# A change to a kernel

A Trainium2 kernel in Tile. Each change is traced through the code before it is run; then its result is given, and at the end why.

## The reference

~~~python
import numpy as np
import jax
import jax.numpy as jnp
def _softmax(x, axis=-1):
    return jax.nn.softmax(x, axis=axis)
def _gelu(x):
    return jax.nn.gelu(x, approximate=True)
def _silu(x):
    return jax.nn.silu(x)
def _sigmoid(x):
    return jax.nn.sigmoid(x)
def _layernorm(x, axis=-1, eps=1e-5):
    m = jnp.mean(x, axis=axis, keepdims=True)
    v = jnp.var(x, axis=axis, keepdims=True)
    return (x - m) / jnp.sqrt(v + eps)
def _scatter_add(tgt, idx, src, axis=0):
    return tgt.at[idx].add(src)
def _segment_sum(src, seg, n):
    return jax.ops.segment_sum(src, seg, n)
kernel_name = 'mk_conv_preact_d1_conv_nchw512_2eafdf'
def setup_inputs(seed: int = 0):
    np.random.seed(seed)
    _w = jnp.asarray
    def _rec_inputs():
        import jax
        import jax.numpy as jnp
        _gk = jax.random.key(seed)
        x = -0.0002928 + 1 * jax.random.normal(jax.random.fold_in(_gk, 1), (8, 512, 32, 32), jnp.float32)
        return x
    x = _rec_inputs()
    def _L0_conv_setup():
        import jax, jax.numpy as jnp
        import numpy as np
        B, C1, C2, N, F, HEADS, E = (8, 512, 512, 2, 32, 4, 0.5)
        C = int(C2 * E)
        HD = C // HEADS
        BN_EPS = 0.001
        def conv2d(x, w, pad):
            return jax.lax.conv_general_dilated(x, w, (1, 1), [(pad, pad), (pad, pad)], dimension_numbers=('NCHW', 'OIHW', 'NCHW'))
        def bn_eval(x, p):
            g, b, m, v = p
            s = (g / jnp.sqrt(v + BN_EPS))[:, None, None]
            return (x - m[:, None, None]) * s + b[:, None, None]
        def cbs(x, w, p, pad):
            return jax.nn.silu(bn_eval(conv2d(x, w, pad), p))
        def bot_attention(x, qkv_w, rw, rh):
            b, c, h, w = x.shape
            hw = h * w
            qkv = conv2d(x, qkv_w, 0).reshape(b, 3, HEADS, HD, hw)
            q, k, v = (qkv[:, 0], qkv[:, 1], qkv[:, 2])
            r = (rw + rh).reshape(1, HEADS, HD, hw)
            logits = jnp.einsum('bhdi,bhdj->bhij', q, k + r) * HD ** (-0.5)
            a = jax.nn.softmax(logits, axis=-1)
            out = jnp.einsum('bhij,bhdj->bhdi', a, v)
            return out.reshape(b, c, h, w)
        key = jax.random.key(seed)
        ks = iter(jax.random.split(key, 32))
        def nrm(shape, s=0.05):
            return jax.random.normal(next(ks), shape, jnp.float32) * s
        def bnp(cc):
            return jnp.stack([1.0 + 0.1 * jax.random.normal(next(ks), (cc,), jnp.float32), 0.1 * jax.random.normal(next(ks), (cc,), jnp.float32), 0.1 * jax.random.normal(next(ks), (cc,), jnp.float32), 0.5 + jax.random.uniform(next(ks), (cc,), jnp.float32)])
        return {'x': jax.random.normal(next(ks), (B, C1, F, F), jnp.float32), 'cv1_w': nrm((2 * C, C1, 1, 1)), 'cv1_bn': bnp(2 * C), 'cv2_w': nrm((C2, (2 + N) * C, 1, 1)), 'cv2_bn': bnp(C2), 'm_cv1_w': nrm((N, C, C, 3, 3)), 'm_cv1_bn': jnp.stack([bnp(C) for _ in range(N)]), 'm_qkv_w': nrm((N, 3 * C, C, 1, 1)), 'm_rw': jax.random.normal(next(ks), (N, 1, HEADS, HD, 1, F), jnp.float32), 'm_rh': jax.random.normal(next(ks), (N, 1, HEADS, HD, F, 1), jnp.float32), 'm_cv2_w': nrm((N, C, C, 1, 1)), 'm_cv2_bn': jnp.stack([bnp(C) for _ in range(N)])}
    _L0_conv_all = _L0_conv_setup()
    _L0_conv_in = {k: v for k, v in _L0_conv_all.items() if k in ('cv1_w', 'cv1_bn', 'cv2_w', 'cv2_bn', 'm_cv1_w', 'm_cv1_bn', 'm_qkv_w', 'm_rw', 'm_rh', 'm_cv2_w', 'm_cv2_bn', )}
    del _L0_conv_all
    return {
        "x": x,
        "L0_conv_cv1_w": _L0_conv_in["cv1_w"],
        "L0_conv_cv1_bn": _L0_conv_in["cv1_bn"],
        "L0_conv_cv2_w": _L0_conv_in["cv2_w"],
        "L0_conv_cv2_bn": _L0_conv_in["cv2_bn"],
        "L0_conv_m_cv1_w": _L0_conv_in["m_cv1_w"],
        "L0_conv_m_cv1_bn": _L0_conv_in["m_cv1_bn"],
        "L0_conv_m_qkv_w": _L0_conv_in["m_qkv_w"],
        "L0_conv_m_rw": _L0_conv_in["m_rw"],
        "L0_conv_m_rh": _L0_conv_in["m_rh"],
        "L0_conv_m_cv2_w": _L0_conv_in["m_cv2_w"],
        "L0_conv_m_cv2_bn": _L0_conv_in["m_cv2_bn"],
    }
def reference(x, L0_conv_cv1_w, L0_conv_cv1_bn, L0_conv_cv2_w, L0_conv_cv2_bn, L0_conv_m_cv1_w, L0_conv_m_cv1_bn, L0_conv_m_qkv_w, L0_conv_m_rw, L0_conv_m_rh, L0_conv_m_cv2_w, L0_conv_m_cv2_bn):
    import jax
    import jax.numpy as jnp
    def _L0_conv_ref(x, cv1_w, cv1_bn, cv2_w, cv2_bn, m_cv1_w, m_cv1_bn, m_qkv_w, m_rw, m_rh, m_cv2_w, m_cv2_bn):
        import jax, jax.numpy as jnp
        import numpy as np
        B, C1, C2, N, F, HEADS, E = (8, 512, 512, 2, 32, 4, 0.5)
        C = int(C2 * E)
        HD = C // HEADS
        BN_EPS = 0.001
        def conv2d(x, w, pad):
            return jax.lax.conv_general_dilated(x, w, (1, 1), [(pad, pad), (pad, pad)], dimension_numbers=('NCHW', 'OIHW', 'NCHW'))
        def bn_eval(x, p):
            g, b, m, v = p
            s = (g / jnp.sqrt(v + BN_EPS))[:, None, None]
            return (x - m[:, None, None]) * s + b[:, None, None]
        def cbs(x, w, p, pad):
            return jax.nn.silu(bn_eval(conv2d(x, w, pad), p))
        def bot_attention(x, qkv_w, rw, rh):
            b, c, h, w = x.shape
            hw = h * w
            qkv = conv2d(x, qkv_w, 0).reshape(b, 3, HEADS, HD, hw)
            q, k, v = (qkv[:, 0], qkv[:, 1], qkv[:, 2])
            r = (rw + rh).reshape(1, HEADS, HD, hw)
            logits = jnp.einsum('bhdi,bhdj->bhij', q, k + r) * HD ** (-0.5)
            a = jax.nn.softmax(logits, axis=-1)
            out = jnp.einsum('bhij,bhdj->bhdi', a, v)
            return out.reshape(b, c, h, w)
        t = cbs(x, cv1_w, cv1_bn, 0)
        ys = [t[:, :C], t[:, C:]]
        for i in range(N):
            yi = ys[-1]
            z = cbs(yi, m_cv1_w[i], m_cv1_bn[i], 1)
            z = bot_attention(z, m_qkv_w[i], m_rw[i], m_rh[i])
            z = jax.nn.silu(bn_eval(conv2d(z, m_cv2_w[i], 0), m_cv2_bn[i]))
            ys.append(yi + z)
        return cbs(jnp.concatenate(ys, axis=1), cv2_w, cv2_bn, 0)
    def _gn(v, G=32, eps=1e-5):
        B_, C_, H_, W_ = v.shape
        g = v.reshape(B_, G, C_ // G, H_, W_)
        m = jnp.mean(g, axis=(2, 3, 4), keepdims=True)
        s = jnp.var(g, axis=(2, 3, 4), keepdims=True)
        return ((g - m) / jnp.sqrt(s + eps)).reshape(v.shape)
    def _ln_c(v, eps=1e-6):
        m = jnp.mean(v, axis=1, keepdims=True)
        s = jnp.var(v, axis=1, keepdims=True)
        return (v - m) / jnp.sqrt(s + eps)
    def _ln_t(v, eps=1e-5):
        m = jnp.mean(v, axis=-1, keepdims=True)
        s = jnp.var(v, axis=-1, keepdims=True)
        return (v - m) / jnp.sqrt(s + eps)
    def _to_tokens(v):
        B_, C_, H_, W_ = v.shape
        return v.reshape(B_, C_, H_ * W_).transpose(0, 2, 1)
    def _from_tokens(t, like):
        B_, C_, H_, W_ = like.shape
        return t.transpose(0, 2, 1).reshape(B_, C_, H_, W_)
    x = x + _L0_conv_ref(_gn(x), L0_conv_cv1_w, L0_conv_cv1_bn, L0_conv_cv2_w, L0_conv_cv2_bn, L0_conv_m_cv1_w, L0_conv_m_cv1_bn, L0_conv_m_qkv_w, L0_conv_m_rw, L0_conv_m_rh, L0_conv_m_cv2_w, L0_conv_m_cv2_bn)
    return x
~~~

## The kernel

This version passes the check below. Parts that the changes do not touch are left out, as marked.

~~~python
from contextlib import ExitStack, nullcontext
from types import SimpleNamespace
import concourse.bass as bass
import concourse.tile as tile
from concourse import mybir
from concourse._compat import with_exitstack
from concourse.bass import ts
from concourse.masks import make_identity
F32 = mybir.dt.float32
I32 = mybir.dt.int32
AF = mybir.ActivationFunctionType
ALU = mybir.AluOpType
# ... lines 13 to 19 left out
HD = 64
# ... lines 21 to 38 left out
):
# ... lines 40 to 42 left out
    N, C = m_cv1_w.shape[:2]
    F = m_rw.shape[2]
    NX = C1 // P
# ... lines 46 to 49 left out
    NH = HW // HALF
    ROWS = HALF // F
    SCALE = HD**-0.5
    NT = F // 4
    TILES = NT * NT
    G = 2
    NP = B // G
    NI = 3
    CPS = ((0, 5), (1, 2), (3, 4))
    RING = 10
    NG = NM * NH
    KB, CO = (2 + N) * NM // 2, C2 // 2
    assert B % G == 0 and NP >= 2 and N == 2
    const = ctx.enter_context(tc.tile_pool(name="const", bufs=1))
# ... lines 64 to 66 left out
    def load_x(pool, b, c, bufs):
        xt = pool.tile([P, HW], F32, tag="x", name="x", bufs=bufs)
        src = x[b, ts(c, P), :] if isinstance(b, int) else x[bass.ds(b, 1), ts(c, P), :][0]
        nc.sync.dma_start(xt, src)
        return xt
# ... lines 72 to 79 left out
    Y1, Y2 = ypad[:G], ypad[G:]
# ... lines 81 to 92 left out
    xs = [load_x(act, 0, c, NX) for c in range(NX // 2)]
# ... lines 94 to 102 left out
    NBN = 2 * NM + 2 * N * NM + NO
# ... lines 104 to 107 left out
        at = bn_at
# ... lines 109 to 113 left out
    bn_m2 = [bn_slot(m_cv2_bn[n], NM) for n in range(N)]
# ... lines 115 to 158 left out
    def make_sq(n, tiles, sums):
        blocks = [[t.rearrange("p (w c o) -> p c w o", w=3, c=NM)[:, o] for t in tiles] for o in range(NM)]
        last = sums_of(blocks, sums)
# ... lines 162 to 206 left out
    def loader(key):
        kind = key[0]
        if kind == "u":
            _, n, oc, i, cp = key
            w = ring([P, NM, 2, 2, P], "u")
            nc.sync.dma_start(w, u_dram[n][oc][i][cp])
        elif kind == "sq":
            _, n, _, j = key
# ... lines 215 to 230 left out
    def feed(keys):
        for key in keys:
            if key not in fed:
                fed[key] = loader(key)
# ... lines 235 to 237 left out
    def units(n):
        return [("u", n, oc, i, cp) for oc in range(NM) for i in range(NI) for cp in (1, 2, 0)]
# ... lines 240 to 243 left out
        for j, (at, size) in enumerate(SQ):
# ... lines 245 to 265 left out
    sh = const.tile([P, NBN], F32, name="sh")
    bh = const.tile([P, NBN], F32, name="bh")
    rstd = const.tile([P, NBN], F32, name="rstd")
    u_dram = [
        [
            [[tc.dram_tile([P, NM, 2, 2, P], F32, name=f"u{n}{oc}{i}{cp}") for cp in range(3)] for i in range(NI)]
# ... lines 272 to 275 left out
    v_dram = [[tc.dram_tile([P, 2, 2 * P], F32, name=f"v{i}{cp}") for cp in range(3)] for i in range(NI)]
# ... lines 277 to 279 left out
    def make_u(n, oc, k, area, full=None):
# ... lines 281 to 283 left out
        for i in (2, 0, 1):
            if i == 0:
                tt(mid[:, 1], g0, g2, ALU.add)
                tt(mid[:, 0], mid[:, 1], g1, ALU.add)
                last = tt(mid[:, 1], mid[:, 1], g1, ALU.subtract)
            elif i == 1:
                stt(mid[:, 1], g2, 4.0, g0, ALU.mult, ALU.add)
                stt(mid[:, 0], g1, 2.0, mid[:, 1], ALU.mult, ALU.add)
                last = stt(mid[:, 1], g1, -2.0, mid[:, 1], ALU.mult, ALU.add)
            rows = raw[:, 0::2] if i == 2 else mid
            c0, c1, c2 = (rows[:, :, c] for c in range(3))
            if full:
                us = [full[i, cp][:, k] for cp in range(3)]
            else:
                us = [ring([P, 2, 2, P], "u_new") for cp in range(3)]
            (u0, u5), (u1, u2), (u3, u4) = ((u[:, :, 0], u[:, :, 1]) for u in us)
            if i < 2:
                yield last
            nc.scalar.activation(u0, c0, AF.Identity, scale=0.25)
# ... lines 303 to 308 left out
            last = stt(u4, c1, -2.0, u4, ALU.mult, ALU.add)
            if not full or k == NM - 1:
                for cp in range(3):
                    dst = u_dram[n][oc][i][cp]
                    nc.gpsimd.dma_start(dst if full else dst[:, k], full[i, cp] if full else us[cp])
            yield last
# ... lines 315 to 333 left out
        a = ap.rearrange("p (h w) -> p h w", w=F) if len(ap.shape) == 2 else ap
        return bass.AP(tensor=a.tensor, offset=a[:, :, 3:].offset, ap=[a.ap[0], a.ap[1], [-1, 4], [4, NT]])
    def inner(yp, c, half):
        return yp[:, 1 + half * ROWS : 1 + (half + 1) * ROWS, c, :]
    def side(yp, half):
# ... lines 339 to 346 stand in the diff
            return ps_big.tile([P, 2, HALF], F32, tag="big", name="p_ps")
        def conv1x1(w_of, rhs_of, nk, ks=None, ps=None, ends=None, by_half=False):
            if ps is None:
                ps = ps_big.tile([P, NH, HALF], F32, tag="big", name="ps")
# ... lines 351 to 353 left out
            for k, half in sorted(order, key=lambda a: a[1]) if by_half else order:
                last_product[0] = nc.tensor.matmul(
# ... lines 356 to 358 left out
        def tiles_in(yp, put, is_=(0, 1, 2), ec=None):
# ... lines 360 to 369 left out
            for i in is_:
# ... lines 371 to 407 left out
                v05, v12, v34 = (put(i, cp) for cp in range(3))
# ... lines 409 to 416 left out
                last = tt(v12[:, 1], a, b, ALU.subtract)
            return last
        def conv3x3(n, vs, u_of, z, groups=G, summed=None):
# ... lines 420 to 426 left out
            for oc in range(NM):
                dst = z[:, oc].rearrange("p g x -> p (g x)").rearrange("p (t r w) -> p r t w", r=4, w=F)
                for i in range(NI):
                    us = u_of(oc, i)
# ... lines 431 to 503 left out
        def over_groups(ps, src):
            for h in range(2):
                r = slice(h * HD, (h + 1) * HD)
                ins = nc.tensor.matmul(ps[r], gmat[r, r], src[r], start=True, stop=True)
            return ins
        def gn_mean(mv, n=NX, pool=ps_big, tag="big"):
# ... lines 510 to 518 left out
        def gn_rstd(dev, n=NX, pool=ps_big, tag="big"):
            ps = pool.tile([P, n], F32, tag=tag, name="gv_ps")
            ins = over_groups(ps, dev)
            gr = small.tile([P, n], F32, tag="gr", name="gr")
            read = nc.vector.tensor_scalar(gr, ps, GN_EPS, None, ALU.add)
            nc.gpsimd.tensor_tensor(gr, gr, mhalf[:, :n], ALU.pow)
            return gr, ins, read
        def stats_by_act(mv, xts):
            n = len(xts)
            total = small.tile([P, n], F32, tag="gr", name="total")
            mean = small.tile([P, n], F32, tag="gm", name="mean")
            square = small.tile([P, n], F32, tag="dev", name="square")
            def each(func, to, **kw):
                for c in range(n):
                    bias = {k: v[:, c : c + 1] for k, v in kw.items()}
                    junk = act.tile([P, HW], F32, tag="acc", name="junk", bufs=2)
                    nc.scalar.activation(junk, xts[c], func, accum_out=to[:, c : c + 1], **bias)
            each(AF.Identity, total)
            nc.vector.tensor_scalar(mean, total, -1.0 / HW, None, ALU.mult)
            each(AF.Square, square, bias=mean)
            nc.vector.tensor_scalar(mv[:, :, 0], total, 1.0 / HW, None, ALU.mult)
            nc.vector.tensor_scalar(mv[:, :, 1], square, 1.0 / HW, None, ALU.mult)
        def group_norm_part(xts, by_act=False):
            n = len(xts)
            mv = small.tile([P, n, 2], F32, tag="mv", name="mv", bufs=2)
            if by_act:
                stats_by_act(mv, xts)
            else:
                for c in range(n):
                    gn_stats(mv, c, xts[c])
# ... lines 549 to 551 left out
            gr, multiplied, read = gn_rstd(dev, n, ps_av, "av")
            shift = small.tile([P, n], F32, tag="dev", name="shift")
            nc.gpsimd.tensor_tensor(shift, gm, gr, ALU.mult)
            shifted = nc.gpsimd.tensor_scalar(shift, shift, -1.0, None, ALU.mult)
            for c in range(n):
                for half in range(NH):
                    part = xts[c][:, ts(half, HALF)]
                    applied = nc.scalar.activation(
                        part, part, AF.Identity, scale=gr[:, c : c + 1], bias=shift[:, c : c + 1]
                    )
            yield multiplied, read, applied, shifted
        def group_norm(xts):
            mv = small.tile([P, NX, 2], F32, tag="mv", name="mv", bufs=2)
            for c in range(NX):
                gn_stats(mv, c, xts[c])
                yield
            gm, dev, _ = gn_mean(mv)
            yield
            gr, _, _ = gn_rstd(dev)
            shift = small.tile([P, NX], F32, tag="dev", name="shift")
            nc.gpsimd.tensor_tensor(shift, gm, gr, ALU.mult)
# ... lines 573 to 579 stand in the diff
            kr = act.tile([P, NM, HW], F32, tag="k", name="kr")
            vT = act.tile([P, NJ, C], F32, tag="v", name="vT")
            def qk(c):
                for which in (1, 0):
                    o = which * C + c * P
# ... lines 585 to 587 left out
                    for half in range(NH):
# ... lines 589 to 591 left out
                        dst = img(kr[:, c, ts(half, HALF)])
                        rw = rw_sb[:, n, c, :].unsqueeze(1).to_broadcast([P, ROWS, F])
                        rh = rh_sb[:, n, c, ts(half, ROWS)].unsqueeze(2).to_broadcast([P, ROWS, F])
                        nc.vector.tensor_tensor(dst, img(ps[:, half, :]), rw, ALU.add)
                        nc.vector.tensor_tensor(dst, dst, rh, ALU.add)
# ... lines 597 to 613 left out
        def first_sum(z):
            t = act.tile([P, 2, HALF], F32, tag="pt", name="t_z", bufs=n_pt)
            nc.vector.tensor_tensor(t[:, 0], z[:, 0, ts(1, HALF)], z[:, 0, ts(0, HALF)], ALU.subtract)
            return t
        def project_strassen(n, z, w, t, early=None, middle=None):
# ... lines 619 to 622 left out
            def kept(name):
                a = act.tile([P, 2, HALF], F32, tag="pt", name=name, bufs=n_pt)
# ... lines 625 to 643 left out
            for c in range(NM):
                rs.append(act.tile([P, HW], F32, tag="pt", name="r_in", bufs=n_pt))
                nc.sync.dma_start(rs[c], r_dram[n][c])
            def add_r(c, half, src=None):
                dst = kr[:, c, ts(half, HALF)]
                return tt(dst, dst if src is None else src, rs[c][:, ts(half, HALF)], ALU.add)
# ... lines 650 to 652 left out
            t34 = act.tile([P, 2, HALF], F32, tag="pt", name="t_z", bufs=n_pt)
# ... lines 654 to 664 left out
            q0, _, v0 = places(0, 0)
# ... lines 666 to 692 left out
            with tc.issue_after(freed.ins):
                tt(v3, v2, v_of(m5_v), ALU.add)
                last = tt(v2, v2, v_of(ps_v[:, 0]), ALU.subtract)
            with tc.issue_after(last.ins):
                tt(k1, k1, u[:, 1], ALU.add)
                last = add_r(0, 1)
            with tc.issue_after(last.ins):
# ... lines 700 to 705 left out
        def attention_fast(qkv, ao, at, behind, at_once=False):
            q, kr, vT, later = qkv
            behind.get(-1, lambda: None)()
# ... lines 709 to 713 left out
            def logits(pair):
# ... lines 715 to 717 left out
                for i, (_, j) in enumerate(pair):
                    pt = act.tile([P, 2, HALF], F32, tag="pt", name="pt", bufs=n_pt)
                    pts[pair[0]].append(pt)
                    ps = ps_big.tile([P, 2, HALF], F32, tag="big", name="l_ps")
                    for hd in range(2):
                        r = slice(hd * HD, (hd + 1) * HD)
                        for kh in range(2):
                            o = j * P + kh * HD
                            nc.tensor.matmul(
# ... lines 727 to 733 stand in the diff
                if j0 == 0 and g == 1:
                    accs[g] = None
                    return exp
                return add_up(pair)
            def add_up(pair):
                g, j0 = pair[0]
                pt = pts[pair[0]]
                if j0 == 0:
                    accs[g] = act.tile([P, 2, HALF], F32, tag="acc", name="acc", bufs=2)
                    return nc.vector.tensor_tensor(accs[g], pt[0], pt[1], ALU.add)
                for i in range(PAIR):
                    ins = nc.vector.tensor_tensor(accs[g], accs[g], pt[i], ALU.add)
                return ins
            def times_v(pair):
                g, j0 = pair[0]
                c, half = groups[g]
                pt = pts.pop(pair[0])
                if j0 == 0:
                    avs[g] = ps_av.tile([P, 2, HALF], F32, tag="av", name="av_ps")
                for i, (_, j) in enumerate(pair):
                    for kh in range(2):
                        r = slice(kh * HD, (kh + 1) * HD)
                        for hd in range(2):
                            o = c * P + hd * HD
                            nc.tensor.matmul(
                                avs[g][hd * HD : (hd + 1) * HD, kh, :], vT[r, j, o : o + HD],
                                pt[i][r, hd, :], start=(j == 0), stop=(j == NJ - 1),
                            )
                if j0 + PAIR == NJ:
                    av = avs.pop(g)
                    dst = ao[:, c, ts(half, HALF)]
                    nc.scalar.copy(dst, av[:, 0])
                    evicted[0] = nc.vector.tensor_tensor(dst, av[:, 1], dst, ALU.add)
# ... lines 767 to 781 left out
            def last_sums(g):
# ... lines 783 to 792 left out
                rows = [act.tile([P, HALF], F32, tag="h", name="s_row", bufs=2) for _ in range(2)]
# ... lines 794 to 816 left out
            def scale(g, rs):
                c, half = groups[g]
                dst = ao[:, c, ts(half, HALF)]
# ... lines 820 to 846 left out
            if not at_once:
                with tc.issue_after(added.ins):
                    scale(g - 1, rss.pop(g - 1))
                return SimpleNamespace(
                    sums=lambda: s_drams.update({g: sums(g)}),
                    spread=lambda: rss.update({g: spread(g, s_drams[g])}),
                    scale=lambda: scale(g, rss.pop(g)),
# ... lines 854 to 863 left out
        def attention_general(n, z):
# ... lines 865 to 871 left out
            for c in range(NM):
                for ib in range(NIB):
                    sums = small.tile([P, NIC, 2], F32, tag="sums", name="sums")
                    pts = [act.tile([P, NJ, IB], F32, tag="gpt", name="gpt", bufs=2) for _ in range(2)]
                    for ic in range(NIC):
                        i0 = ib * IB + ic * P
                        for hd in range(2):
# ... lines 879 to 888 left out
                            nc.vector.tensor_scalar(nm, nm, SCALE, None, ALU.mult)
                            e = act.tile([P, HW], F32, tag="x", name="e", bufs=NX)
                            nc.scalar.activation(
                                e, flat, AF.Exp, bias=nm, scale=SCALE, accum_out=sums[:, ic, hd : hd + 1]
# ... lines 893 to 919 left out
        def cv1_products(w_of, xts, oc, ks=range(NX), ps=None):
            return conv1x1(
                lambda k: w_of(k)[:, ts(oc, P)], lambda k, half: xts[k][:, ts(half, HALF)], NX, ks, ps, (0, NX - 1)
            )
        def cv1(w_of, xts, y0s, y1, ocs, begun={}):
            for oc in ocs:
                ks = range(NX // 2 if oc in begun else 0, NX)
                ps = cv1_products(w_of, xts, oc, ks, begun.get(oc))
                for half in range(NH):
                    dst = y0s[half][:, oc, :] if oc < NM else inner(y1, oc - NM, half)
                    silu(planes(dst), natural(ps[:, half, :]), bn_cv1 + oc)
        def m2(n, ao, yi, dst_of):
            pss = [ps_big.tile([P, NH, HALF], F32, tag="big", name="m2_ps") for _ in range(NM)]
            for half in range(NH):
                for oc in range(NM):
                    for k in range(NM):
                        nc.tensor.matmul(
                            pss[oc][:, half, :], m2_sb[:, n, k, ts(oc, P)], ao[:, k, ts(half, HALF)],
                            start=(k == 0), stop=(k == NM - 1),
                        )
# ... lines 940 to 946 stand in the diff
            return conv1x1(lambda k: w_of(k)[:, ts(oc, P)], rhs_of, (2 + N) * NM, ks, ps, ends, by_half)
        def product(ps, w, rhs, parts=(0, 1), onto=False, outs=(0, 1)):
            for part in parts:
                for o in outs:
# ... lines 951 to 957 left out
        def strassen(b, ws, top, tags, tile_of):
# ... lines 959 to 986 left out
            def finish(i, src):
                o, half = blocks[i]
                for at in range(2):
                    t = act.tile([P, HALF], F32, tag="t", name="c_out", bufs=4)
                    silu(from_planes(t), by_slot(src[:, at, :]), bn_cv2 + 2 * o + at)
# ... lines 992 to 1023 left out
        def strassen_cv1(w, xts, y0s, y1, t_tile):
            b11, b12, b21, b22 = (
                [xts[2 * i + c][:, ts(half, HALF)] for c in range(2)] for i in range(2) for half in range(NH)
# ... lines 1027 to 1041 left out
            def to(dst, ps):
                if len(dst.shape) == 3:
                    nc.scalar.copy(planes(dst.rearrange("p c f -> p (c f)")), natural(ps.rearrange("p c f -> p (c f)")))
                    return dst
                for c in range(2):
                    nc.scalar.copy(planes(dst[:, c]), natural(ps[:, c]))
                return dst
# ... lines 1049 to 1052 left out
            def go_on():
                to(y0_2, product(w["s4"], b22))
                ps = product(w["12"], b21, kept["ps"])
                for oc in range(NM):
                    silu(planes(y0s[0][:, oc, :]), natural(ps[:, oc, :]), bn_cv1 + oc)
            def sums():
                kept["t"] = t1, t2, t3, t4 = [t_tile() for _ in range(4)]
# ... lines 1060 to 1065 left out
            def rest(i):
                t = [kept["t"][i][:, c] for c in range(2)]
                ps = product(w[("s1", "s2", "s3", "22")[i]], t)
                if i < 2:
                    kept[("m5", "m6")[i]] = to(spare("x", NX), ps)
# ... lines 1071 to 1073 left out
                tt(kept["m1"], kept["m6"], kept["m1"], ALU.add)
                tt(y0_2, y0_2, kept["m1"], ALU.add)
                tt(y0_2, y0_2, kept["m5"], ALU.add)
            def add_y1():
                tt(y1_2, y1_2, img2(kept["m1"]), ALU.add)
# ... lines 1079 to 1085 stand in the diff
                return last
            return begin, go_on, sums, rest, add_y0, add_y1, finish
        def cv2_part(w_of, rhs_of, oc, tag):
            ps = cv2_products(w_of, rhs_of, oc, range(2 * NM), ends=(0, 2 * NM - 1))
            part = act.tile([P, HW], F32, tag=tag, name="part")
# ... lines 1091 to 1093 left out
        def cv2(b, w_of, rhs_of, parts=None):
# ... lines 1095 to 1108 left out
            for _ in range(4):
                residual()
            done = 0
            for oc in range(NO):
                ks = range(2 * NM if parts else 0, (2 + N) * NM)
                ps = cv2_products(w_of, rhs_of, oc, ks, ends=(ks[0], ks[-1]), by_half=oc == NO - 1)
                for n, size in enumerate(sizes(oc)):
                    _, at, _ = places[done]
                    final = parts and oc == NO - 1
                    t = act.tile([P, HALF], F32, tag=("h", "h", "rs")[n] if final else "h", name="t", bufs=4 if final and n == 2 else 2)[:, :size]
                    src = ps[:, at // HALF, at % HALF : at % HALF + size]
                    if parts:
                        part = parts[oc][:, at : at + size]
                        nc.vector.tensor_tensor(part, src, part, ALU.add)
                        src = part
                    silu(from_planes(t), by_slot(src), bn_cv2 + oc)
# ... lines 1125 to 1130 left out
    small = fast.enter_context(tc.tile_pool(name="small", bufs=4))
    ps_big = fast.enter_context(tc.tile_pool(name="ps_big", bufs=3, space=PSUM))
    ps_av = fast.enter_context(tc.tile_pool(name="ps_av", bufs=1, space=PSUM))
# ... lines 1134 to 1139 left out
        for half in range(NH):
            nc.gpsimd.dma_start(y0_dram[b][half], y0s[half])
        nc.gpsimd.dma_start(y1_dram[b], inside(y1))
    def load_tops(b, y1=None):
        y0s = [act.tile([P, NM, HALF], F32, tag="x", name="y0_in", bufs=NX) for _ in range(NH)]
        for half in range(NH):
# ... lines 1146 to 1148 left out
        y1s = [act.tile([P, ROWS, NM, F], F32, tag="x", name="y1_in", bufs=NX) for _ in range(NH)]
        for half in range(NH):
            nc.sync.dma_start(y1s[half].rearrange("p h c w -> p (h c w)"), y1_dram[b][:, ts(half, NM * HALF)])
        return [[img2(y0s[half]), y1s[half].rearrange("p h c w -> p c h w")] for half in range(NH)]
    def v_units():
        vs = {}
        for i in range(NI):
            if i == 2:
                both = act.tile([P, 2, 2, G, 2 * P], F32, tag="v", name="v_in")
            for cp in range(3):
                if i < 2:
                    vs[i, cp] = act.tile([P, 2, G, 2 * P], F32, tag="pt", name="v_in", bufs=6)
                elif cp < 2:
                    vs[i, cp] = both[:, cp]
                else:
                    vs[i, cp] = act.tile([P, 2, G, 2 * P], F32, tag="x", name="v_in", bufs=NX)
        return vs
    def putter(vs, g):
        return lambda i, cp: vs[i, cp][:, :, g]
    Y0S, Y1S = range(NM), range(NM, 2 * NM)
    Y_ORDER = [*Y1S, *Y0S]
    loaded = s.table_of(AF.Silu)
# ... lines 1171 to 1173 left out
    _, _, (_, read, _, _) = s.group_norm_part(xs[: NX // 2])
    norm = s.group_norm_part(xs[NX // 2 :])
    chunk = make_u(0, 1, 0, areas[0, 1, 0])
    with tc.issue_after(read.ins):
        with tc.issue_after(loaded.ins):
            for _ in range(2):
                made = next(chunk)
        next(norm)
    with tc.issue_after(made.ins):
        for _ in range(3):
            made = next(chunk)
    begun = {}
    def begin(oc, ks):
        begun[oc] = s.cv1_products(w1_of, xs, oc, ks, begun.get(oc))
        return s.last_product[0]
    first = begin(Y_ORDER[0], [0])
    with tc.issue_after(first.ins), tc.issue_after(made.ins):
        averaged = next(norm)
    with tc.issue_after(averaged.ins):
# ... lines 1193 to 1196 left out
    with tc.issue_after(first.ins):
        multiplied, _, applied, shifted = next(norm)
    with tc.issue_after(multiplied.ins):
        begin(Y_ORDER[1], [1])
        begin(Y_ORDER[2], range(NX // 2))
    with tc.issue_after(made.ins), tc.issue_after(shifted.ins):
# ... lines 1203 to 1205 left out
        for _ in range(2):
            made = next(chunk)
    with tc.issue_after(made.ins):
        nc.vector.tensor_tensor(sh, bnp[:, :, 0], rstd, ALU.mult)
        nc.vector.tensor_tensor(bh, bnp[:, :, 2], sh, ALU.mult)
        nc.vector.tensor_tensor(bh, bnp[:, :, 1], bh, ALU.subtract)
        for at in bn_m1:
            last = nc.vector.tensor_scalar(sh[:, at : at + NM], sh[:, at : at + NM], 1 / 36, None, ALU.mult)
    with tc.issue_after(last.ins), tc.issue_after(applied.ins):
        norm = s.group_norm_part(xs_second, by_act=True)
        next(norm)
# ... lines 1217 to 1219 left out
    with tc.issue_after(made.ins):
        averaged = next(norm)
        multiplied, _, applied, shifted = next(norm)
    with tc.issue_after(averaged.ins):
        for i in (2, 0, 1):
            for cp in range(3):
                first_units[i, cp] = ring([P, NM, 2, 2, P], "u_new")
# ... lines 1227 to 1230 left out
    s.cv1(w1_of, xs, y0s, Y1[0], Y_ORDER, begun)
    keep_y(0, y0s, Y1[0])
    for n in range(N):
        load_m2(n)
    rooms = [inside(yp) for yp in Y2]
# ... lines 1236 to 1239 left out
        for room in rooms for j in range(2)
    ]
    y0s = new_y0()
    s.cv1(w1_of, xs_second, y0s, Y1[1], Y_ORDER)
    keep_y(1, y0s, Y1[1])
# ... lines 1245 to 1252 stand in the diff
        fed["u", 0, 0, i, cp] = u
    for p in range(NP):
        ia, ib = G * p, G * p + 1
        more = p + 1 < NP
        direct = p == 0
        at_of = lambda b, n: (b * N + n) * NM * NH
        def u_of(n):
            return lambda oc, i: [take(("u", n, oc, i, cp)) for cp in range(3)]
        def new_z():
            return act.tile([P, NM, G, HW], F32, tag="z", name="z")
        def t_pt():
            return act.tile([P, NM, HALF], F32, tag="pt", name="t_x", bufs=6)
# ... lines 1265 to 1271 left out
        def next_cv1(which, xts, y1, b):
            y0s = new_y0()
            nothing = lambda: None
            if direct:
                ws = [take(("w1", which, j)) for j in range(2)]
                one = lambda oc: s.cv1(lambda k: ws[k // 2][:, k % 2], xts, y0s, y1, [oc])
# ... lines 1278 to 1282 left out
            f = s.strassen_cv1(take_blocks("sw", None, which, SW_NAMES), xts, y0s, y1, t_qk)
# ... lines 1284 to 1289 left out
        feed(units(0) + sqs(0, 0))
        z = new_z()
        t = s.conv3x3(0, vs, u_of(0), z, summed=z[:, :, 0])
        xs = norm = None
        if more:
            xs = [load_x(act, ia + 2, c, NX) for c in range(NX)]
            norm = s.group_norm(xs)
            feed(cv1_keys(0))
        feed(sqs(0, 1))
# ... lines 1299 to 1302 left out
        def filters(keys):
            for oc, k, at in keys:
                yield from make_u(1, oc, k, load_raw(1, oc, k, Y2[at]))
        def step_norm():
            next(norm, None) if norm else None
        def step_u():
            next(more_u, None)
        def begin_cv1(which, y1, b):
            def run():
                nonlocal nxt
                if more:
# ... lines 1314 to 1334 stand in the diff
            q_sums = [act.tile([P, 2, 3, P], F32, tag=tag, name="sq_new") for tag in ("p1", "p2")]
            before = behind[3, 2]
            behind[3, 2] = lambda: (before(), make_sq(1, q_tiles, [t[:, j] for t in q_sums for j in range(2)]))
        end = s.attention_fast(qkv, z[:, :, 0], at_of(ia, 0), behind)
        for made in more_u:
            pass
        v_new = {}
        def put_away(i, cp):
            v_new[i, cp] = t = act.tile([P, 2, 2 * P], F32, tag="t", name="v_new", bufs=4)
            return t
        def store(i):
            for cp in range(3):
                nc.gpsimd.dma_start(v_dram[i][cp], v_new.pop((i, cp)))
# ... lines 1348 to 1350 left out
        def m2_a():
            return s.m2(0, z[:, :, 0], Y1[0], lambda oc, half: inner(Y2[0], oc, half))
        if more and not direct:
# ... lines 1354 to 1360 left out
            end.scale()
            last = m2_a()
            for i in range(2, 4):
                nxt.rest(i)
            with tc.issue_after(last.ins):
                t = s.first_sum(z[:, :, 1])
# ... lines 1367 to 1376 stand in the diff
        else:
            t = s.first_sum(z[:, :, 1])
            if more:
                nxt.go_on()
            def middle():
                end.spread()
                end.scale()
                m2_a()
                if more:
# ... lines 1386 to 1410 stand in the diff
            def run():
# ... lines 1412 to 1419 stand in the diff
            tops = load_tops(ib, Y1[1])
            top_w = [take(("w2", j)) for j in range(2)]
            w2_top = lambda k: top_w[k // 2][:, k % 2]
            ys = {0: tops}
# ... lines 1424 to 1428 left out
            behind[NG] = parts_of([0])
            behind[NG + 1] = parts_of([1])
        end = s.attention_fast(qkv, z[:, :, 1], at_of(ib, 0), behind, at_once=True)
        for made in more_u:
# ... lines 1433 to 1448 stand in the diff
        feed(units(1) + sqs(1, 0))
        z = new_z()
        t = s.conv3x3(1, vs, u_of(1), z, summed=z[:, :, 0])
        feed(sqs(1, 1))
# ... lines 1453 to 1457 left out
        behind = {NG: start_b}
        if more:
            behind |= {(1, 1): nxt.adds, (2, 1): nxt.adds2}
        if p == 0:
            halves = load_halves()
            behind[1] = lambda: make_sw(halves)
        end = s.attention_fast(qkv, z[:, :, 0], at_of(ia, 1), behind)
        if more:
            y3a = [held("p3"), held("p4")]
        else:
            y3a = [act.tile([P, NM, HALF], F32, tag="x", name="y_half", bufs=NX) for _ in range(NH)]
        def middle():
            end.spread()
            end.scale()
            s.m2(1, z[:, :, 0], Y2[0], lambda oc, half: img(y3a[half][:, oc, :]))
# ... lines 1473 to 1480 stand in the diff
        ws = sums1 = None
        if p == 0:
            ws = {name: load_ws(name) for name in ("21", "22", "11", "12")}
            new, sums1, sums2 = make_ws(ws)
            ws |= new
            w_of = lambda name: ws[name]
        else:
            feed([("ws", p, name) for name in WS_NAMES])
# ... lines 1489 to 1493 left out
        if more:
            feed(units(0)[:3])
        top = load_tops(ia, None if more else Y1[0])
# ... lines 1497 to 1503 left out
        if more:
# ... lines 1505 to 1507 left out
        a1, a1_more, a2, a3 = s.strassen(ia, w_of, top, tags_a, tile_of)
        behind = {NG: a1}
        if p == 0:
            behind |= {0: sums1, 1: sums2}
        end = s.attention_fast(qkv, z[:, :, 1], at_of(ib, 1), behind)
# ... lines 1513 to 1517 left out
        end.scale()
        last = s.m2(1, z[:, :, 1], Y2[1], lambda oc, half: img(y3b[:, half, oc, :]))
        a3([[side(Y2[0], half), img2(y3a[half])] for half in range(NH)])
        bottom = [[side(Y2[1], half), img2(y3b[:, half])] for half in range(NH)]
        if more:
# ... lines 1523 to 1527 left out
            vs = v_units()
            ecs = [{}, {}]
            for g in range(G):
                s.tiles_in(Y1[g], putter(vs, g), [0, 1], ecs[g])
            b3(bottom)
            feed(units(0))
            for g in range(G):
                s.tiles_in(Y1[g], putter(vs, g), [2], ecs[g])
# ... lines 1536 to 1553 left out
    with tc.If(held_all < P):
        with ExitStack() as gs:
            g_act = gs.enter_context(tc.tile_pool(name="g_act", bufs=1))
# ... lines 1557 to 1562 left out
            with tc.For_i(0, B, 1) as b:
                xts = [load_x(g_act, b, c, NX) for c in range(NX)]
# ... lines 1565 to 1597 left out
def _laid_out(inputs):
    import numpy as np
    a = {k.removeprefix("L0_conv_"): np.asarray(v) for k, v in inputs.items()}
    b, c1, f, _ = a["x"].shape
# ... lines 1602 to 1634 left out
~~~

## The check

Each version is built for the chip and then run in the instruction-level simulator with its race detector on. The run must end, and the outputs must be finite and agree with the reference within bounds. A version can fail by a data race, a semaphore race, a deadlock, NaN or inf, wrong values, a read of memory that it has not written, or a refusal by the build. The simulator fills memory that was never written with NaN and refuses most reads of bytes that still belong to an earlier tile. Tile gives a tile its slot at its first write; tiles of one tag take their slots in the order in which the code first writes them, while other ready work may be reordered; a deadlock over slots is found when the kernel is built. The race detector takes semaphore waits and drains, with what follows from them, as order. Queue order serves between TensorE's matmuls and transposes, except in the row-tile case below; on another engine it does not order a compute instruction's write after an earlier compute instruction's read, whatever the distance. It also counts as data races, when nothing orders them, two engines on one PSUM bank and 32-partition quadrant, reads included; two matmuls from different row tiles of one tiling mode into one bank and quadrant; and two Pool instructions in which different Q7 cores both read or both write the same 16 partitions, the cores being counted from each operand's start partition. A wait on an engine's compute instruction covers its earlier compute instructions. Most reads of SBUF or PSUM bytes last written under another tensor's name are refused, padding included.

## Change 1, to the kernel above

~~~diff
--- before.py
+++ after.py
@@ -339,8 +339,14 @@
         return yp[:, 1 + half * ROWS : 1 + (half + 1) * ROWS].rearrange("p h c w -> p c h w")
     def stages(act, small, ps_big, ps_av, n_pt):
         def silu(dst, src, k):
-            return nc.scalar.activation(dst, src, AF.Silu, scale=sh[:, k : k + 1], bias=bh[:, k : k + 1])
-        silu_in, last_product = [], [None]
+            silued[0] = nc.scalar.activation(
+                dst, src, AF.Silu, scale=sh[:, k : k + 1], bias=bh[:, k : k + 1]
+            )
+            return silued[0]
+        silu_in, last_product, silued, last_exp, m2_silu = [], [None], [None], [None], [None]
+        def exp_table():
+            with tc.issue_after(silued[0].ins):
+                table_of(AF.Exp)
         def table_of(func):
             return nc.scalar.activation(spare, zero, func)
         def big():
@@ -573,7 +579,10 @@
             nc.gpsimd.tensor_scalar(shift, shift, -1.0, None, ALU.mult)
             yield
             for c in range(NX):
-                nc.scalar.activation(xts[c], xts[c], AF.Identity, scale=gr[:, c : c + 1], bias=shift[:, c : c + 1])
+                with tc.issue_after(last_exp[0].ins) if last_exp[0] else nullcontext():
+                    nc.scalar.activation(
+                        xts[c], xts[c], AF.Identity, scale=gr[:, c : c + 1], bias=shift[:, c : c + 1]
+                    )
                 yield
         def project(n, z, w):
             q = act.tile([P, NM, HW], F32, tag="q", name="q")
@@ -727,7 +736,7 @@
                                 ps[kh * HD : (kh + 1) * HD, hd, :], kr[r, c, o : o + HD],
                                 q[r, c, ts(half, HALF)], start=True, stop=True,
                             )
-                    exp = nc.scalar.activation(pt, ps, AF.Exp, scale=SCALE)
+                    last_exp[0] = exp = nc.scalar.activation(pt, ps, AF.Exp, scale=SCALE)
                 if pair is pairs[-1]:
                     with tc.issue_after(exp.ins):
                         silu_in.append(table_of(AF.Silu))
@@ -940,7 +949,7 @@
             for half in range(NH):
                 for oc in range(NM):
                     t = act.tile([P, HALF], F32, tag="t", name="t", bufs=4)
-                    silu(t, pss[oc][:, half, :], bn_m2[n] + oc)
+                    m2_silu[0] = silu(t, pss[oc][:, half, :], bn_m2[n] + oc)
                     last = nc.vector.tensor_tensor(dst_of(oc, half), img(t), inner(yi, oc, half), ALU.add)
             return last
         def cv2_products(w_of, rhs_of, oc, ks, ps=None, ends=None, by_half=False):
@@ -1079,7 +1088,7 @@
                 tt(y1_1, y1_2, y1_1, ALU.subtract)
                 return tt(y1_2, y1_2, img2(kept["m5"]), ALU.add)
             def finish():
-                with tc.issue_after(silu_in[-1].ins):
+                with tc.issue_after(silu_in[-1].ins), tc.issue_after(m2_silu[0].ins):
                     for dst, bn in ((y1_1, bn_cv1 + NM), (y1_2, bn_cv1 + NM), (y0_2, bn_cv1)):
                         for oc in range(NM):
                             last = silu(dst[:, oc], dst[:, oc], bn + oc)
@@ -1245,8 +1254,9 @@
     vs = v_units()
     with tc.issue_after(made.ins):
         ecs = [{}, {}]
-        for g, i in ((0, 0), (0, 1), (1, 0), (1, 1), (0, 2), (1, 2)):
-            last = s.tiles_in(Y1[g], putter(vs, g), [i], ecs[g])
+        for i in range(NI):
+            for g in range(G):
+                last = s.tiles_in(Y1[g], putter(vs, g), [i], ecs[g])
     with tc.issue_after(last.ins):
         make_sq(0, tiles, sums)
     for (i, cp), u in first_units.items():
@@ -1314,21 +1324,22 @@
                     nxt = next_cv1(which, xs, y1, b)
                     nxt.begin()
             return run
-        def hooks(norms, every=1, extra={}):
+        def hooks(norms, us=(), extra={}):
             calls = {}
             for g in range(NG):
                 for at in range(4):
                     key = (g, at) if at else g
                     calls[key] = [step_norm] if key in norms else []
-                    if (4 * g + at) % every == 0:
+                    if 4 * g + at in us:
                         calls[key].append(step_u)
                     if key in extra:
                         calls[key].append(extra[key])
             return {key: (lambda fs: lambda: [f() for f in fs])(fs) for key, fs in calls.items()}
-        NORMS = ((0, 3), (1, 1), (1, 3), (2, 1), (2, 2), (2, 3), 3, (3, 1), (3, 2), (3, 3))
+        NORM_A = ((0, 2), (0, 3), (1, 1), (1, 2), (1, 3), 2, (2, 1), (2, 2), (2, 3), 3)
+        NORM_B = ((0, 2), (0, 3), (1, 2), (1, 3), 2, (2, 1), (2, 2), (2, 3))
         if p == 0:
             more_u = filters([(0, 0, 0)])
-        behind = hooks(NORMS, 2) | {NG: begin_cv1(0, Y1[0], ia + 2)}
+        behind = hooks(NORM_A, range(0, 16, 2)) | {NG: begin_cv1(0, Y1[0], ia + 2)}
         if p == 0:
             q_tiles = [act.tile([P, 3 * C], F32, tag=tag, name="qkv_raw") for tag in ("p3", "p4")]
             load_qkv(1, q_tiles)
@@ -1367,10 +1378,7 @@
                 nxt.adds2()
             nxt.finish()
             nxt.keep()
-            with tc.issue_after(s.silu_in[-1].ins):
-                s.table_of(AF.Exp)
-            xs = [load_x(act, ia + 3, c, NX) for c in range(NX)]
-            norm = s.group_norm(xs)
+            s.exp_table()
             feed(cv1_keys(1))
             feed(units(1)[:6])
             qkv = s.project_strassen(0, z[:, :, 1], take_blocks("sq", 0, 1, SQ_NAMES), t)
@@ -1386,25 +1394,29 @@
                     for i in range(2, 4):
                         nxt.rest(i)
                     nxt.keep()
-                with tc.issue_after(s.silu_in[-1].ins):
-                    s.table_of(AF.Exp)
+                s.exp_table()
             if not more:
                 feed(units(1)[:6])
             qkv = s.project_strassen(
                 0, z[:, :, 1], take_blocks("sq", 0, 1, SQ_NAMES), t, early=end.sums, middle=middle
             )
-            norm = None
-            if more:
+            if p == 0:
                 make_r(1, load_r(1))
-                for _ in range(12):
-                    step_u()
-                xs = [load_x(act, ia + 3, c, NX) for c in range(NX)]
-                norm = s.group_norm(xs)
                 feed(cv1_keys(1))
                 feed(units(1)[:6])
         def tiles_later(i):
             s.tiles_in(Y2[0], put_away, [i], ec)
             store(i)
+        norm = None
+        if p == 0:
+            for _ in range(16):
+                step_u()
+        tiles_later(1)
+        if more:
+            xs = [load_x(act, ia + 3, c, NX) for c in range(NX)]
+            norm = s.group_norm(xs)
+            for _ in range(2):
+                step_norm()
         parts = {}
         ys = {}
         def parts_of(ocs):
@@ -1412,8 +1424,7 @@
                 for oc in ocs:
                     parts[oc] = s.cv2_part(w2_top, rhs_direct, oc, f"p{oc + 1}")
             return run
-        extra = {i: (lambda i: lambda: tiles_later(i))(i) for i in range(NI)}
-        behind = hooks(NORMS, 1, {(0, 2): extra[0], (1, 2): extra[1], (2, 2): extra[2]}) | {
+        behind = hooks(NORM_B, range(8, 16), {1: lambda: tiles_later(2)}) | {
             NG: begin_cv1(1, Y1[1], ia + 3), NG + 1: lambda: nxt.go_on()
         }
         if not more:
@@ -1433,16 +1444,17 @@
             pass
         if more:
             nxt.sums()
+        vs = v_units()
+        for i in range(1, NI):
+            for cp in range(3):
+                nc.sync.dma_start(vs[i, cp][:, :, 0], v_dram[i][cp])
+        s.tiles_in(Y2[0], putter(vs, 0), [0])
         last = s.m2(0, z[:, :, 1], Y1[1], lambda oc, half: inner(Y2[1], oc, half))
         if more:
             for i in range(4):
                 nxt.rest(i)
         else:
             parts_of([2, 3])()
-        vs = v_units()
-        for i in range(NI):
-            for cp in range(3):
-                nc.sync.dma_start(vs[i, cp][:, :, 0], v_dram[i][cp])
         with tc.issue_after(last.ins):
             s.tiles_in(Y2[1], putter(vs, 1))
             end.check()
@@ -1473,8 +1485,7 @@
             if more:
                 nxt.finish()
                 nxt.keep()
-            with tc.issue_after(s.silu_in[-1].ins):
-                s.table_of(AF.Exp)
+            s.exp_table()
         qkv = s.project_strassen(
             1, z[:, :, 1], take_blocks("sq", 1, 1, SQ_NAMES), t, early=end.sums, middle=middle
         )
~~~

### Trace

1. Hunks in order.
   - `silu` stores `silued[0]`; `exp_table()` puts an Exp table load behind the last silu.
   - `group_norm`'s applies are put behind `last_exp[0]`; `last_exp` is set in `logits`.
   - `m2` records `m2_silu[0]`, and the Strassen `finish` waits on it too.
   - Start-up `tiles_in` order over (g, i) changes.
   - `hooks` takes a set of step indices, with `NORM_A` and `NORM_B`.
   - The Exp load, `load_x(ia + 3)` and `group_norm` move out of the two branches (tag `x`).
   - For p == 0, `feed(cv1_keys(1))` and `feed(units(1)[:6])` stay in the branch, while the `step_u` calls move after it, 12 becoming 16.
   - `tiles_later(1)` runs before the attention, `tiles_later(2)` at hook 1, and part 0 goes straight into `vs`.
   - `v_units()` moves ahead of `m2` and `nxt.rest` (tags `pt`, `v`, `x`).

2. Scalar edges. Could `exp_table` or `finish` wait on something later? `silued[0]` and `m2_silu[0]` hold instructions already created. In the p > 0 branch `last = m2_a()` precedes `nxt.finish()`, so `m2_silu[0]` is not None. In the last `middle`, `s.m2(1, ...)` also precedes `finish`. Each edge points backward on the Scalar queue, so these edges alone cannot form a cycle.

3. `last_exp` in `group_norm`. The generator body runs when stepped, and `last_exp[0]` is then an exp already traced. Before any attention it is None and `nullcontext()` serves, which the kernel imports. That closes it.

4. Start-up tiles. The old order was (0,0),(0,1),(1,0),(1,1),(0,2),(1,2); the new one is (0,0),(1,0),(0,1),(1,1),(0,2),(1,2). Both keep each g's parts ascending with its own `ecs[g]`. First writes in `pt` are still vs[0,*] then vs[1,*], six tiles for `bufs=6`. The cache lines inside `tiles_in` are left out.

5. Norm steps. `group_norm` yields after each of four stats, after the mean, after the shift, and after each of four applies: 4 + 1 + 1 + 4 = 10. `NORM_A` has 10 keys. `NORM_B` has 8 plus 2 direct steps, 10. The last apply is traced before `begin_cv1` at NG.

6. Parts of v. `tiles_later(1)` stores `v_dram[1]` and hook 1 stores `v_dram[2]`. After the attention, `for i in range(1, NI)` reads 1 and 2, and `s.tiles_in(Y2[0], putter(vs, 0), [0])` writes part 0 with g = 0. The later `s.tiles_in(Y2[1], putter(vs, 1))` fills g = 1. `putter` gives `[:, :, g]`, shape [P, 2, 2P], the shape of `put_away`'s tile. Y2[0] is written by `m2_a` earlier in both branches. Every half has a writer.

7. Tag `x` with the earlier `vs[2, 2]`. Four slots hold xs. `nxt.sums()` comes before `v_units()`, and visible `rest` multiplies kept `t` tiles. The new tile takes its slot before `spare("x", NX)` for m5 and m6. One vs tile plus m5, m6 and possibly m1 is at most four, the same set that was alive before. No extra slot is asked for by the printed lines.

8. `u_dram` for n = 1 in pair p = 0. `units(1)` begins with oc = 0, i = 0 and i = 1, cp in (1, 2, 0), so `[:6]` names u_dram[1][0][0..1][*]. The loader is `nc.sync.dma_start(w, u_dram[n][oc][i][cp])` into `[P, NM, 2, 2, P]`: it reads both k = 0 and k = 1. `feed` calls it at once and keeps the tile in `fed`, so nothing loads it again.

9. Who writes both k halves? `make_u` without `full` writes `dst[:, k]` by a gpsimd DMA per (oc, k). The first generator is `filters([(0, 0, 0)])`: oc = 0, k = 0 only. It is drained by `for made in more_u: pass` after the first attention. Is k = 1 written before the feed?

10. Yield counts. Visible yields per chunk are one at the end of each i and one more for i < 2, five in all; lines 303 to 308 are left out. The 8 hook steps of the first attention go to one chunk. The new second set is 16 + 8 = 24 steps, which fits three such chunks: (0,1), (1,0), (1,1) for n = 1. The list for the second `more_u` is left out, but the three remaining chunks have to be there unless start-up made one.

11. Old order in the p = 0 branch: `make_r`, 12 calls of `step_u`, load x, then `feed(units(1)[:6])`. Twelve steps cover an 8-step chunk, so k = 1 of oc = 0 was stored before the read was traced. New order: `make_r(1, load_r(1))`, `feed(cv1_keys(1))`, `feed(units(1)[:6])`, and only after the branch `for _ in range(16): step_u()`. No `step_u` is printed between the drain of the first generator and this feed.

12. Trip by hand: key ("u", 1, 0, 0, 1). At the feed, `u_dram[1][0][0][1][:, 0]` has been stored by chunk (0,0), while `[:, 1]` has no store yet. Dependencies follow the traced order, so the later store becomes a write after this read and cannot supply it. The same holds for the other five keys. The DMA reads never-written DRAM, which the second `conv3x3(1, vs, u_of(1), ...)` would then multiply.

13. Other pairs. For p > 0 the n = 1 tensors are complete, so the feed in the Strassen branch or under `if not more` is sound. Only p = 0 is affected.

14. Weighing. The norm counts, v parts and Scalar edges close. The moved `step_u` calls leave the feed of `units(1)[:6]` ahead of the chunk that writes k = 1, on every schedule. The doubt is the unprinted second list. The forecast is a read of unwritten memory at the first pair, before any output could show NaN.

Verdict before the run: it reads memory that it has not written, or goes out of bounds (chance of passing: 14 in 100).

### Result

The version produced NaN or inf.

~~~text
NonfiniteError: u1001_150 has 65536 nan elements, 50%
~~~

## Trying a fix

Steps 11 and 12 found this. `u1001_150` is `u_dram[1][0][0][1]`; it holds 128·2·2·2·128 = 131072 elements, so 65536 NaN is exactly the unstored k = 1 half. The feed must follow the steps that store it, where the change now runs them.

~~~diff
--- before.py
+++ after.py
@@ -1403,6 +1403,4 @@
             if p == 0:
                 make_r(1, load_r(1))
-                feed(cv1_keys(1))
-                feed(units(1)[:6])
         def tiles_later(i):
             s.tiles_in(Y2[0], put_away, [i], ec)
@@ -1412,4 +1410,6 @@
             for _ in range(16):
                 step_u()
+            feed(cv1_keys(1))
+            feed(units(1)[:6])
         tiles_later(1)
         if more:
~~~

Sixteen steps cover chunk (0, 1) with at most eight yields likely per chunk, so both halves are stored before all six loads, and the loads wait for those stores. Eight fed tiles leave two of `RING = 10` slots during later steps, as before. Left-out cache lines in `tiles_in`, now entered at part 1, and a slot deadlock are the remaining risks; the first fault could have hidden the former. Chance of passing: 80 in 100.

The patched version passed the check.

The run confirms that feeding after the 16 steps cures the fault; the patched version was not run on a chip. It gives up issuing the six filter loads before those steps. It also delays `feed(cv1_keys(1))`, which the fault did not need. "Eight fed tiles leave two" guesses at the left-out `cv1_keys`, and the eight yields per chunk rest on left-out lines. The pass shows no second fault in `tiles_in`, and no deadlock.

## Why change 1 failed

The deciding rule is program order: dependencies follow the order in which the code is traced, so a load gets what was written before it, and `fed` keeps the loaded tile without reloading it. The NaN fill comes from the check. In the kernel before the change, 12 `step_u()` calls stood ahead of the same feed.

By the code, a chip would also load a half not yet written, so `conv3x3(1, ...)` would use stale filter bytes; not run.

The trace in hindsight. Steps 8, 11 and 12 decided it. Step 14 holds in "before any output could show NaN": the message reports NaN in an intermediate, not in an output. What failed is the verdict's class, since the check reported the unwritten half as NaN and not as a refused read. Step 1 is false in saying that the Exp load moves out of the two branches: it stays in each as `s.exp_table()`, and only `load_x(ia + 3)` and `group_norm` move out. The failure does not depend on it.

Step 10 rested on the unprinted second filter list and on lines 303 to 308; "an 8-step chunk" in step 11 was inferred from eight hook calls. The 50% confirms that one half was written and one was not, and the patched version shows that 16 steps suffice before the feed. Step 7's slot count leaned on unprinted Strassen lines; the patched version keeps that order and passes.

To carry over. When steps that store parts of a DRAM tile, or loads of that tile, are moved, check that each load still comes in program order after the steps storing the parts that it reads. A cached early load is not repeated.
